# A change to a kernel

A Trainium2 kernel in raw Bass. Each change is traced through the code before it is run; then its result is given, and at the end why.

## The inputs

From the reference program:

~~~python
kernel_name = 'mk_early_fusion_embed_d1_tok_img768_r4_3b362c'
~~~

The reference program's inputs, by name, type and shape:

~~~text
x: float32 [8, 3, 128, 128]
x_txt: int32 [8, 128]
itok_BS_0_4999: int32 [8, 128]
mask_BS_i0_1: int32 [8, 128]
pos_BS: int32 [8, 128]
L0_tok_patch_w: float32 [192, 3, 16, 16]
L0_tok_patch_b: float32 [192]
L0_tok_ln_g: float32 [192]
L0_tok_ln_b: float32 [192]
L0_tok_qkv_w: float32 [192, 576]
L0_tok_qkv_b: float32 [576]
L0_tok_proj_w: float32 [192, 192]
L0_tok_proj_b: float32 [192]
L0_tok_ff1_w: float32 [192, 768]
L0_tok_ff1_b: float32 [768]
L0_tok_ff2_w: float32 [768, 192]
L0_tok_ff2_b: float32 [192]
L0_txt_word_table: float32 [30522, 192]
L0_txt_domain_table: float32 [1250, 128]
L0_txt_pos_table: float32 [128, 192]
L0_txt_type_table: float32 [2, 192]
L0_txt_proj_w: float32 [192, 128]
L0_txt_proj_b: float32 [192]
L0_txt_ln_gamma: float32 [192]
L0_txt_ln_beta: float32 [192]
L0_attn_ln1_g: float32 [192]
L0_attn_ln1_b: float32 [192]
L0_attn_attn_qkv_w: float32 [192, 576]
L0_attn_attn_qkv_b: float32 [576]
L0_attn_attn_proj_w: float32 [192, 192]
L0_attn_attn_proj_b: float32 [192]
L0_attn_ssm_qkv_w: float32 [192, 576]
L0_attn_ssm_qkv_b: float32 [576]
L0_attn_ssm_out_w: float32 [192, 192]
L0_attn_ssm_out_b: float32 [192]
L0_attn_ssm_ln_g: float32 [192]
L0_attn_ssm_ln_b: float32 [192]
L0_attn_out_w: float32 [192, 192]
L0_attn_out_b: float32 [192]
L0_attn_mlp_w1: float32 [192, 768]
L0_attn_mlp_b1: float32 [768]
L0_attn_mlp_w2: float32 [768, 192]
L0_attn_mlp_b2: float32 [192]
L0_attn_lnm_g: float32 [192]
L0_attn_lnm_b: float32 [192]
L0_ffn_gate_w: float32 [16, 192]
L0_ffn_shared_wg: float32 [2, 192, 768]
L0_ffn_shared_wu: float32 [2, 192, 768]
L0_ffn_shared_wd: float32 [2, 768, 192]
L0_ffn_wg: float32 [16, 192, 768]
L0_ffn_wu: float32 [16, 192, 768]
L0_ffn_wd: float32 [16, 768, 192]
~~~

## The kernel

This version passes the check below. Parts that the changes do not touch are left out, as marked.

~~~python
import numpy as np
import concourse.bass as bass
from concourse import mybir
from contextlib import ExitStack
F32 = mybir.dt.float32
I32 = mybir.dt.int32
U32 = mybir.dt.uint32
ALU = mybir.AluOpType
ACT = mybir.ActivationFunctionType
AX = mybir.AxisListType
B = 8
IMG = 64
TXT = 128
L = IMG + TXT
D = 192
DM = 128
DR = D - DM
REST = (slice(DR, DM), slice(0, DR))
FF = 768
FM = FF // 128
NH, DH = 12, 16
HG = NH // 4
NI = B * IMG
IT = NI // 128
PAIRS = B // 2
PT = 2 * L
TP = PT // 128
NT = PAIRS * TP
# ... lines 29 to 37 left out
HS = 32
UNITS = 6
GROUPS = PAIRS * HG
# ... lines 41 to 46 stand in the diff
DOWN_BANKS = (7, 5, 6)
CHUNKS = ((0, 0), (1, 0), (0, 1), (1, 1), (0, 2), (1, 2))
EARLY = 4
COLS = {}
_c = 0
for _name, _n in [("tok_ln_g", 2), ("tok_ln_b", 2), ("tok_ff1_b", FM), ("tok_ff2_b", 2), ("tok_q_b", HG),
                  ("tok_k_b", HG), ("tok_v_b", 2), ("tok_proj_b", 2), ("ln1_g", 2), ("ln1_b", 2), ("q_b", 3), ("k_b", 3),
                  ("attn_proj_b", 2), ("ssm_ln_g", 2), ("ssm_ln_b", 2),
                  ("lnm_g", 2), ("lnm_b", 2), ("mlp_b1", FM), ("iota", 1), ("kind", 1)]:
    COLS[_name] = _c
    _c += _n
NCOL = _c
# ... lines 59 to 64 left out
def build(nc, a, out):
    ctx = ExitStack()
    with ctx:
# ... lines 68 to 73 left out
        cols = sb("cols", [128, NCOL])
# ... lines 75 to 104 left out
        X = sb("X", [128, 2, NTOK])
        chosen = sb("chosen", [128, TOPK, NT, E_R])
        weight = sb("weight", [128, TOPK, NT])
        earlier = sb("earlier", [128, 128])
# ... lines 109 to 119 left out
        PS = ctx.enter_context(nc.psum_tensor("PS", [128, 8, 512], F32))
# ... lines 121 to 123 left out
        ld_txt = sem("ld_txt")
# ... lines 125 to 143 left out
        S = {n: sem(n) for n in names}
        scr = ExitStack()
        def tb(name, shape, dt=F32):
            return scr.enter_context(nc.sbuf_tensor(name, shape, dt))
        w_tff1 = tb("w_tff1", [128, 3, 3, 128])
        w_tff2 = tb("w_tff2", [128, FM, D])
        w_tproj = tb("w_tproj", [128, 3, 128])
# ... lines 151 to 153 left out
        y1T = tb("y1T", [128, 2, NI])
        words = tb("words", [128, B, D])
        aTA = tb("aTA", [128, 2, NI])
        ptA = tb("ptA", [128, HP, 128])
        w_patch = tb("w_patch", [128, FM, D])
# ... lines 159 to 170 stand in the diff
        pe_tab = tb("pe_tab", [128, 2, IMG])
        gam_txt = tb("gam_txt", [128, D])
        bet_txt = tb("bet_txt", [128, D])
        tq = tb("tq", [128, HG, NI])
        tk = tb("tk", [128, HG, NI])
        pA = tb("pA", [128, 2, NH, IMG])
        zA = tb("zA", [128, IT, D])
        oA = tb("oA", [128, IT, D])
        tv = tb("tv", [128, B, HP, DH + 1])
        mxA = tb("mxA", [128, NH])
        rcA = tb("rcA", [128, NH])
        pb2 = tb("pb2", [128, 2])
        ids = tb("ids", [128, 2, B], I32)
# ... lines 184 to 220 left out
        before = tb3("before", [128, NT, E_R])
# ... lines 222 to 245 left out
        def col(name, i=0, n=128):
            return cols[0:n, COLS[name] + i:COLS[name] + i + 1]
        def row(name, n=D):
            return rows[0:1, ROWS[name]:ROWS[name] + n]
        def values_at(p, s, kind, lo=0, hi=128, n=DH, count=1):
# ... lines 251 to 259 left out
        def head_rows(g, r, linear):
            first = (32 * (r // 2) if not linear else 64 + 32 * (r // 2)) if g == 2 else 64 * g + 32 * (r // 2)
# ... lines 262 to 275 left out
        def in_order(tile):
            def outer(eng, first, last):
                for i in range(first):
                    tile(i, i // 2, i % 2)
                rounds = (RT - first - last) // 2
                with eng.Fori(0, rounds) as r:
                    for k in range(2):
                        i = first + k
                        tile(r * 2 + i, r + i // 2, i % 2)
                for i in range(first + 2 * rounds, RT):
# ... lines 286 to 289 left out
        def _(sp):
            for dst, name in ((w_patch, "w_patch"), (patches, "patches")):
                sp.dma_start(dst[:, :, :], a[name]).then_inc(ld_patch, 16)
# ... lines 293 to 300 stand in the diff
            for dst, name in ((pe_tab, "pe_tab"), (w_tff2, "w_tff2"), (w_tv, "w_tv"), (w_tproj, "w_tproj")):
                sp.dma_start(dst[:, :, :], a[name]).then_inc(ld_tok, 16)
            sp.dma_start(b_ff2[:, :], a["b_ff2"]).then_inc(ld_tok, 16)
            for dst, name in ((w_qk, "w_qk"), (w_m1, "w_m1")):
                sp.dma_start(dst[:, :, :, :], a[name]).then_inc(ld_attn, 16)
            for dst, name in ((w_v, "w_v"), (w_so, "w_so"), (w_out, "w_out"), (w_pt, "w_pt"),
                              (w_m2, "w_m2"), (w_gate, "w_gate"), (rank, "rank")):
                sp.dma_start(dst[:, :, :], a[name]).then_inc(ld_attn, 16)
            for dst, name in ((causal, "causal"), (keep, "keep"), (parity, "parity"), (b_v, "b_v"), (b_so, "b_so"), (b_m2, "b_m2")):
# ... lines 310 to 316 stand in the diff
            sp.wait_ge(set_up, 3)
            sp.dma_start(x_slots.rearrange("(i p) d -> p i d", p=128),
                         zeros[:, :].rearrange("p (o d) -> p o d", o=1).broadcast_to([128, RT, D])).then_inc(S["zeroed"], 16)
            def load_weights(i, at, j):
                e = sp.value_load(expert[0:1, at], min_val=0, max_val=E_R - 1)
                sp.dma_start(w_rgu[:, j, :, :], a["wgu"][bass.ds(e, 1)].rearrange("o p c n -> p (o c) n")).then_inc(S[f"r_w{j}"], 16)
            sp.wait_ge(S["d_slot"], 2)
            for i in range(2):
                load_weights(i, slice(i, i + 1), i)
            sp.wait_ge(S["scattered"], 16 * TOPK * NT)
            def load(i, n, j):
                static = isinstance(i, int)
                at = slice(i, i + 1) if static else bass.ds(i, 1)
                if not static or i >= 2:
                    sp.wait_ge(S["r_xT"], i - 1)
                sp.dma_start(xs[:, j:j + 1, :], x_tiles[at].rearrange("o p d -> p o d")).then_inc(S[f"r_x{j}"], 16)
                if not static or i >= 2:
                    sp.wait_ge(S["r_u"], i - 1)
                    load_weights(i, at, j)
            in_order(load)(sp, 2, 1)
            for i in range(NT):
                sp.wait_ge(S["o_done"], i + 1)
                p, t = divmod(i, TP)
                if t == 0:
                    for k in range(2):
                        sp.dma_start(out[2 * p + k, 0:IMG, :], acc[IMG * k:IMG * k + IMG, i, :]).then_inc(stored, 16)
                else:
                    sp.dma_start(out[2 * p + t - 1, IMG:L, :], acc[:, i, :]).then_inc(stored, 16)
            sp.wait_ge(stored, 16 * 2 * B)
        @block.gpsimd
        def _(pool):
# ... lines 348 to 353 left out
            pool.memset(tv[:, :, :, DH:DH + 1], 1.0).then_inc(set_up, 1)
            def fetch(dst, table, j):
                for b in range(B):
                    pool.indirect_dma_start(dst[:, b, :], None, a[table],
# ... lines 358 to 365 left out
            def text_gain(b):
                pool.wait_ge(S["t_z"], b + 1)
# ... lines 368 to 374 stand in the diff
                if b >= 1:
                    text_gain(b - 1)
            text_gain(B - 1)
            pool.wait_ge(S["t_pm"], 4)
            pool.memset(va[:, :, DH:DH + 1], 1.0)
            pool.memset(va[:, :, DH + 1:HS], 0.0).then_inc(set_up, 1)
            pool.memset(sm[:, :, :], NEG).then_inc(set_up, 1)
            pool.memset(pb[:, :, :, SQ:PT], 0.0)
            for y, eps in enumerate((0.0, 1e-4)):
                ins = pool.memset(eps_sum[:, 12 * y:12 * y + 12], eps)
            ins.then_inc(set_up, 1)
            def norm_power(n, k, tiles):
                pool.wait_ge(S[f"p_ve{k}"], n + 1)
                pool.tensor_tensor(rs_in[:, tiles], ve_in[:, tiles], minus_half[:, 0:1].broadcast_to([128, tiles.stop - tiles.start]),
# ... lines 389 to 400 left out
            def phi(p, k):
                at = 4 * p + k + 1
                chunk = 1 + k // 2
                half = slice(0, 128) if k < 2 else slice(DR, 128)
# ... lines 405 to 414 left out
                if k % 2:
                    pool.tensor_tensor(km[half, chunk, :], km[half, chunk, :], e, ALU.add).then_inc(S["phi"], 1)
                else:
                    pool.tensor_tensor(rt[half, :], rt[half, :], e, ALU.add).then_inc(S["phi_s"], 1)
                    pool.wait_ge(S["phi_s"], 2 * p + k // 2 + 1)
                    for odd in range(2):
                        ins = pool.tensor_tensor(qm[half, odd, chunk, :], rt[half, :],
                                                 parity[half, 2 + odd:3 + odd].broadcast_to([n, PT]), ALU.mult)
                    ins.then_inc(S["phi"], 1)
# ... lines 424 to 430 left out
            for q in range(PAIRS + 1):
# ... lines 432 to 444 left out
                if q == 0:
                    pool.wait_ge(S["p_z"], B + IT)
# ... lines 447 to 490 left out
        def _(act):
# ... lines 492 to 494 left out
            for k in range(2):
                act.wait_ge(S["t_dT"], k + 1)
                act.activation(domT[:, 4 * k:4 * k + 4, :], PS[:, 6 + k, :].rearrange("p (b t) -> p b t", b=4), ACT.Copy).then_inc(S["t_dc"], 1)
            def gelu_tanh(base):
                for m in range(FM):
                    bank = m % 4 if base == 0 else 2 + m % 4
                    act.wait_ge(S["a_ff1"], base + m + 1)
                    act.activation(h1T[:, m, :], PS[:, bank, :], ACT.Gelu_apprx_tanh, bias=col("tok_ff1_b", m)
                                   ).then_inc(S["a_h"], 1)
            gelu_tanh(0)
            act.wait_ge(S["a_ff2"], 2)
            act.activation(y1T[:, 1, :], PS[:, 5, :], ACT.Identity, bias=col("tok_ff2_b", 1)).then_inc(S["a_y"], 1)
            for g in range(HG):
# ... lines 508 to 516 stand in the diff
                               ACT.Copy).then_inc(S["a_at"], 1)
            for i in range(IT):
                act.wait_ge(S["a_sub"], i + 1)
# ... lines 520 to 523 left out
                act.activation(ptA[:, :, :].rearrange("p h q -> p (h q)"),
                               PS[:, 4:6, :].rearrange("p a b -> p (a b)")[:, 0:HP * 128], ACT.Copy).then_inc(S["a_ptc"], 1)
# ... lines 526 to 529 left out
            def text_out(n):
                act.wait_ge(S["p_zT"], n + 1)
                for c in range(2):
                    seqs = X[:, c, :].rearrange("p (b s) -> p b s", s=L)
# ... lines 534 to 551 stand in the diff
                               scale=parity[rows, 0:1]).then_inc(S["q_even"], 1)
            def keys_out(chunk, bank, rows):
                act.activation(km[rows, chunk, :], PS[rows, bank, 0:PT], ACT.Identity, bias=cols[rows, COLS["k_b"] + chunk:COLS["k_b"] + chunk + 1]
                               ).then_inc(S["k_out"], 1)
            def exponents(p, k, bank, rows):
                c = COLS["q_b" if k % 2 == 0 else "k_b"] + 1 + k // 2
# ... lines 558 to 561 left out
                act.activation(ee[rows, k % 2, :], PS[rows, bank, 0:PT], ACT.Exp, bias=cols[rows, c:c + 1]).then_inc(S["phi_e"], 1)
            def project_out(p, k, banks):
                a, b = banks
# ... lines 565 to 576 left out
            def weights_out(u, hh):
# ... lines 578 to 580 left out
                act.activation(pts[:, hh, :], PS[:, 2, 0:PT], ACT.Copy).then_inc(S["pT_out"], 1)
# ... lines 582 to 588 left out
            def group_out(G, y):
# ... lines 590 to 592 left out
                act.activation(o_raw[:, y, :], PS[:, 3 + y, 0:PT], ACT.Copy).then_inc(S[("o_soft", "o_lin")[y]], 1)
            def attention_out(p):
# ... lines 595 to 598 left out
                act.activation(aoX[:, 1, :], flat[:, 0:2 * PT], ACT.Copy).then_inc(S["aT_out"], 1)
                act.activation(aoX[:, 0, 0:PT], flat[:, 2 * PT:3 * PT], ACT.Copy).then_inc(S["aT_out"], 1)
                act.activation(mix[DR:128, :], flat[DR:128, 3 * PT:4 * PT], ACT.Copy).then_inc(S["aT_out"], 1)
            def linear_turned(p):
                act.wait_ge(S["z1_mm"], p + 1)
                act.activation(zX[:, 1, :], PS[:, 7, 0:PT], ACT.Copy).then_inc(S["z1_out"], 1)
                act.activation(mix[0:DR, :], PS[0:DR, 6, 0:PT], ACT.Copy).then_inc(S["z1_out"], 1)
# ... lines 606 to 610 left out
            def gelu(p):
                for m in range(FM):
# ... lines 613 to 615 left out
                    act.activation(hT[:, m, :], PS[:, UP_BANKS[m], 0:PT], ACT.Gelu, bias=col("mlp_b1", m)).then_inc(S["up_out"], 1)
            def inputs_turned(p):
                act.wait_ge(S["c_x3T"], p + 1)
                act.activation(X[:, :, PT * p:PT * p + PT], PS[:, 6:8, 0:PT], ACT.Copy).then_inc(S["c_x3s"], 1)
            def step(q, j):
# ... lines 621 to 624 left out
                if j == 1 and q == 0:
                    act.wait_ge(S["fold_mm"], 2)
                    act.activation(w_po[:, 0, :], PS[:, 5, 0:D], ACT.Copy).then_inc(S["fold_a"], 1)
                    act.activation(w_po[DR:128, 2, :], PS[DR:128, 6, 0:D], ACT.Copy).then_inc(S["fold_a"], 1)
# ... lines 629 to 656 left out
                elif j == 5:
                    inputs_turned(p)
            act.wait_ge(set_up, 6)
# ... lines 660 to 665 stand in the diff
            def silu(first, last):
                for n in range(first, last + 1):
                    act.wait_ge(S["e_up"], n + 1)
# ... lines 669 to 671 left out
            def silu_loop(first, rounds):
                with act.Fori(0, rounds) as r:
                    for k in range(2):
                        act.wait_ge(S["e_up"], r * 2 + (first + k + 1))
                        act.wait_ge(S["e_gu"], r * 2 + (first + k - 1))
                        act.activation(sg[:, (first + k) % 2, :], PS[:, (first + k) % 2, :], ACT.Silu).then_inc(S["e_sg"], 1)
            def table_of(function, place):
                act.activation(carrier_a[:, place:place + 1], minus_half[:, 0:1], function)
# ... lines 680 to 708 left out
            def results_out(i, n, j):
# ... lines 710 to 712 left out
                act.activation(ys[:, j, :], PS[:, 4 + j, 0:D], ACT.Copy).then_inc(S["r_ye"], 1)
# ... lines 714 to 729 left out
        def _(dve):
# ... lines 731 to 733 left out
            def link(ins, alone=False):
                links[0] += 1
                ins.then_inc(vs, 1)
                dve.wait_ge(vs, links[1] + links[0])
                if alone:
                    carry()
# ... lines 740 to 744 left out
            dve.tensor_scalar(phi_b[:, :], cols[:, COLS["q_b"]:COLS["q_b"] + 6], 1e-4, None, ALU.add)
# ... lines 746 to 748 left out
            for i in range(IT):
                dve.wait_ge(S["a_rs"], i + 1)
                dve.tensor_scalar(zA[:, i, :], PS[:, i, 0:D], mv[:, i, 0:1], rs[:, i:i + 1], ALU.subtract, ALU.mult
                                  ).then_inc(S["a_z"], 1)
            dve.wait_ge(ld_tok, 7 * 16)
# ... lines 754 to 769 stand in the diff
                    dve.wait_ge(gathered[2 + b // 4], 64)
                dve.tensor_tensor(words[:, b, :], PS[:, 6 + b // 2 % 2, D * (b % 2):D * (b % 2) + D], words[:, b, :], ALU.add
                                  ).then_inc(S["t_rd"], 1)
                dve.wait_ge(S["t_rd"], b + 1)
                statistics(words[:, b, :], b, 1e-12, stT[:, :], mvT, veT).then_inc(S["t_ve"], 1)
            def text_norm(b):
# ... lines 776 to 797 stand in the diff
                link(dve.reduce_max(mxA[:, :].rearrange("p (r g) -> p r g", r=4), sc, AX.X))
                if i >= 2:
                    dve.wait_ge(S["a_pT"], i - 1)
                dve.tensor_tensor(pA[:, i % 2, :, :].rearrange("p (r g) k -> p r g k", r=4), sc,
                                  mxA[:, :].rearrange("p (r g o) -> p r g o", r=4, o=1).broadcast_to([128, 4, HG, IMG]),
# ... lines 803 to 805 left out
            def z_in(t):
                return zA[:, t, :] if t < IT else words[:, t - IT, :]
            def norm_statistics(src, tiles, done):
                for t in tiles:
                    ins = dve.bn_stats(st_in[:, t, :], src(t))
                link(ins, True)
                for t in tiles:
                    ins = dve.bn_aggr(mv_in[:, t, :], st_in[:, t, :])
                link(ins)
                at = slice(tiles[0], tiles[-1] + 1)
                dve.tensor_scalar(ve_in[:, at], mv_in[:, at, 1], 1e-5, None, ALU.add).then_inc(S[done], 1)
            def norm_apply(src, dst, tiles, n, ready, done):
                dve.wait_ge(S[ready], n + 1)
                for t in tiles:
                    dve.tensor_scalar(dst(t), src(t), mv_in[:, t, 0:1], rs_in[:, t:t + 1], ALU.subtract, ALU.mult
                                      ).then_inc(S[done], 1)
            def in_h(t):
                return h_sb[:, t, :]
            def in_acc(t):
# ... lines 825 to 846 stand in the diff
                    dve.wait_ge(S["a_on"], i)
                rc = rcA[:, :].rearrange("p (a k o) -> p a k o", a=2, o=1)
                link(dve.reciprocal(rc, o[:, :, :, DH:DH + 1]))
                dve.tensor_tensor(oA[:, i, :].rearrange("p (a k e) -> p a k e", a=2, e=DH), o[:, :, :, 0:DH],
                                  rc.broadcast_to([128, 2, HP, DH]), ALU.mult).then_inc(S["a_on"], 1)
            dve.wait_ge(S["a_pb"], 3)
            for c in range(2):
# ... lines 854 to 859 stand in the diff
                    k = (i * VB + kind_of) * NH
                    dve.memset(va[at:at + 1, k:k + NH, DH:DH + 1], n)
                k = (i * VB + V2T) * NH
                dve.memset(va[0:CH, k:k + NH, 0:DH + 1], 0.0)
            dve.wait_ge(ld_attn, 15 * 16)
            link(dve.tensor_scalar(q_be[:, :], cols[:, COLS["q_b"]:COLS["q_b"] + 3], parity[:, 0:1], None, ALU.mult))
            dve.tensor_tensor(const_b[:, :], cols[:, COLS["attn_proj_b"]:COLS["attn_proj_b"] + 2],
                              cols[:, COLS["ssm_ln_b"]:COLS["ssm_ln_b"] + 2], ALU.add).then_inc(S["set_b"], 1)
            dve.wait_ge(S["set_b"], 1)
            dve.tensor_copy(const_all[:, :, :], const_b[:, :].rearrange("p (c o) -> p c o", o=1).broadcast_to([128, 2, 128]))
            dve.tensor_scalar(w_po[:, 1, :], w_out[:, 1, :], col("ssm_ln_g", 1), None, ALU.mult)
            dve.tensor_scalar(w_po[0:DR, 2, :], w_out[0:DR, 2, :], col("ssm_ln_g", 0, DR), None, ALU.mult).then_inc(S["set_b"], 1)
# ... lines 872 to 893 left out
            def phi_linear(p, k, bank, rows):
                c = 1 + k // 2 + 3 * (k % 2)
                dst = km[rows, 1 + k // 2, :] if k % 2 else rt[rows, :]
                if k % 2 == 0 and 4 * p + k >= 2:
                    dve.wait_ge(S["phi"], 4 * p + k - 1)
                dve.tensor_scalar(dst, PS[rows, bank, 0:PT], phi_b[rows, c:c + 1], 1e-4, ALU.add, ALU.max).then_inc(S["phi_r"], 1)
# ... lines 900 to 923 left out
            def statistics_of(src, done):
                for t in range(TP):
                    ins = dve.bn_stats(st[:, t, :], src(t))
                link(ins, True)
                for t in range(TP):
                    ins = dve.bn_aggr(mv[:, t, :], st[:, t, :])
                link(ins)
                dve.tensor_scalar(ve[:, 0:TP], mv[:, 0:TP, 1], 1e-5, None, ALU.add).then_inc(S[done], 1)
            def normalised(src, dst, p, ready, done):
                dve.wait_ge(S[ready], p + 1)
                for t in range(TP):
                    dve.tensor_scalar(dst(t), src(t), mv[:, t, 0:1], rs[:, t:t + 1], ALU.subtract, ALU.mult).then_inc(S[done], 1)
# ... lines 936 to 939 left out
            def in_acc(p):
# ... lines 941 to 1089 left out
            for k in range(TOPK):
                top, first, hot = r1[:, 2 + k, :], r1[:, 0, :], chosen[:, k, :, :]
# ... lines 1092 to 1111 left out
            for t in range(NT):
                dst = before[:, t + 1, :] if t + 1 < NT else count[:, :]
# ... lines 1114 to 1146 left out
            def add_routed(s, done=None):
                dve.wait_ge(S[f"fetched{s}"], 16 * TOPK * 4)
                for k in range(TOPK):
                    for t in range(4 * s, 4 * s + 4):
                        ins = dve.scalar_tensor_tensor(acc[:, t, :], yg[k][:, t, :], weight[:, k, t:t + 1], acc[:, t, :],
                                                       ALU.mult, ALU.add)
                        if k == TOPK - 1 and done is not None:
                            ins.then_inc(S[done], 1)
# ... lines 1155 to 1168 left out
        def _(pe):
            def accumulate(dst, pairs):
                for k, (lhs, rhs) in enumerate(pairs):
                    mm = pe.matmul(dst, lhs, rhs, start=(k == 0), stop=(k == len(pairs) - 1))
                return mm
            def turn_split(low, high, src):
                pe.transpose(low, src[:, 0:DM], ident[:, :])
                return pe.transpose(high, src[:, DR:D], ident[:, :])
# ... lines 1177 to 1181 left out
            for i in range(IT):
                accumulate(PS[:, i, 0:D], [(patches[:, j, 128 * i:128 * i + 128], w_patch[:, j, :]) for j in range(FM)]
# ... lines 1184 to 1189 left out
            for i in range(IT):
                pe.wait_ge(S["a_z"], i + 1)
                at = slice(128 * i, 128 * i + 128)
                turn_split(PS[:, 4, at], PS[:, 5, at], zA[:, i, :]).then_inc(S["a_zT"], 1)
# ... lines 1194 to 1201 stand in the diff
                    mm = accumulate(PS[:, 6 + k % 2, D * (b % 2):D * (b % 2) + D],
                                    [(domT[:, b, :], w_txt[:, :]), (place_hot[:, b, :], w_pos[:, :]), (kind_hot[:, b, :], w_kind[:, :])])
                mm.then_inc(S["t_pm"], 1)
            def in_pairs(w, k, x, a, b, done):
                pe.matmul(PS[:, a, :], w[:, k, 0, :], x[:, 0, :], start=True, stop=False, skip_group_check=True)
                pe.matmul(PS[:, b, :], w[:, k, 1, :], x[:, 1, :], start=True, stop=False, skip_group_check=True)
                pe.matmul(PS[:, a, :], w[DR:128, k, 2, :], x[DR:128, 1, :], start=False, stop=True, skip_group_check=True
                          ).then_inc(S[done], 1)
                pe.matmul(PS[:, b, :], w[0:DR, k, 2, :], x[0:DR, 0, :], start=False, stop=True, skip_group_check=True
                          ).then_inc(S[done], 1)
            def tok_up(src, base, bank0):
                for k in range(3):
# ... lines 1214 to 1224 stand in the diff
                    mm = pe.matmul(PS[:, 4 + c, :], w_tff2[:, m, DR * c:DR * c + 128], h1T[:, m, :], start=(m == 0), stop=(m == FM - 1),
# ... lines 1226 to 1233 stand in the diff
                    pe.wait_ge(S["a_q"], 1)
# ... lines 1235 to 1254 stand in the diff
                for w in range(2):
                    at = 128 * i + IMG * w
                    for r in range(4):
                        for g in range(HG):
                            mm = pe.matmul(PS[IMG * w:IMG * w + IMG, r, IMG * g:IMG * g + IMG],
                                           tq[32 * r:32 * r + DH, g, at:at + IMG], tk[32 * r:32 * r + DH, g, at:at + IMG],
                                           start=True, stop=True)
                mm.then_inc(S["a_s"], 1)
            def img_turn_outputs(i):
                pe.wait_ge(S["a_on"], i + 1)
                turn_split(PS[:, 7, 256:384], PS[:, 7, 384:512], oA[:, i, :]).then_inc(S["a_oT"], 1)
# ... lines 1266 to 1271 stand in the diff
                if i + 1 < IT:
                    img_scores(i + 1)
                pe.wait_ge(S["a_exp"], i + 1)
                if i >= 1:
                    pe.wait_ge(S["a_ptc"], i)
                for k in range(HP):
                    mm = pe.transpose(PS[:, 4 + k // 4, 128 * (k % 4):128 * (k % 4) + 128],
                                      pA[:, i % 2, 2 * k:2 * k + 2, :].rearrange("p h k -> p (h k)"), ident[:, :])
                mm.then_inc(S["a_pT"], 1)
# ... lines 1281 to 1286 stand in the diff
                        for half in range(2):
                            keys = slice(64 * half, 64 * half + 64)
                            mm = pe.matmul(PS[IMG * w:IMG * w + IMG, 6 + half, (DH + 1) * k:(DH + 1) * (k + 1)],
                                           ptA[keys, k, IMG * w:IMG * w + IMG], tv[keys, 2 * i + w, k, :], start=True, stop=True)
# ... lines 1291 to 1293 left out
            for c in range(2):
                pe.matmul(PS[:, 2 + c, :], w_tproj[:, c, :], aTA[:, c, :], start=True, stop=False, skip_group_check=True)
            for c, rows_c in enumerate(REST):
                pe.matmul(PS[:, 2 + c, :], w_tproj[rows_c, 2, :], aTA[rows_c, 1 - c, :], start=False, stop=True, skip_group_check=True
                          ).then_inc(S["a_pj"], 1)
            def turn_text(n):
                pe.wait_ge(S["p_z"], 4 * n + 4)
                if n >= 1:
                    pe.wait_ge(S["p_xn"], n)
                for b in range(4 * n, 4 * n + 4):
# ... lines 1304 to 1313 stand in the diff
                at = slice(128 * i, 128 * i + 128)
                for m in range(FM):
                    if i == 0:
                        pe.wait_ge(S["a_h"], FM + m + 1)
                    pe.matmul(PS[:, 6 + i % 2, 0:D], h1T[:, m, at], w_tff2[:, m, :], start=(m == 0), stop=False, skip_group_check=True)
# ... lines 1319 to 1330 stand in the diff
                pe.matmul(PS[:, a, 0:PT], w_qk[:, k, 0, :], X[:, 0, at], start=True, stop=False, skip_group_check=True)
                pe.matmul(PS[:, b, 0:PT], w_qk[:, k, 1, :], X[:, 1, at], start=True, stop=False, skip_group_check=True)
                pe.matmul(PS[:, a, 0:PT], w_qk[DR:128, k, 2, :], X[DR:128, 1, at], start=False, stop=True, skip_group_check=True
                          ).then_inc(S["pj_mm"], 1)
                pe.matmul(PS[:, b, 0:PT], w_qk[0:DR, k, 2, :], X[0:DR, 0, at], start=False, stop=True, skip_group_check=True
                          ).then_inc(S["pj_mm"], 1)
            def project_values(p, s, banks):
                a, b = banks
                first = PT * p + L * s
                head, tail = slice(first, first + 128), slice(first + CH, first + L)
                pe.matmul(PS[:, a, 0:2 * D], X[:, 0, head], w_v[:, 0, :], start=True, stop=False, skip_group_check=True)
                pe.matmul(PS[:, b, 0:2 * D], X[:, 1, tail], w_v[:, 1, :], start=True, stop=False, skip_group_check=True)
                pe.matmul(PS[:, a, 0:2 * D], X[DR:128, 1, head], w_v[DR:128, 2, :], start=False, stop=True, skip_group_check=True
                          ).then_inc(S["v_mm"], 1)
                pe.matmul(PS[:, b, 0:2 * D], X[0:DR, 0, tail], w_v[0:DR, 2, :], start=False, stop=True, skip_group_check=True
# ... lines 1346 to 1356 left out
            def scores(q, j):
                g, odd = divmod(j, 2)
                first = PT * q
# ... lines 1360 to 1373 left out
            def linear_scores(q, j):
                g, s = divmod(j, 2)
                first = L * s
# ... lines 1377 to 1454 left out
            def state_out(p):
# ... lines 1456 to 1458 left out
                for t in range(TP):
                    rows = (slice(DR, 128), slice(0, DR))[t % 2]
                    mm = pe.matmul(PS[:, 5 + t, 0:D], half_of(x, 1 - t % 2, t)[rows, :], w_so[rows, 2, :], start=False, stop=True,
                                   skip_group_check=True)
# ... lines 1463 to 1495 left out
            def fold():
                pe.wait_ge(S["set_b"], 2)
                for n, (bank, lo, k) in enumerate(((5, 0, slice(0, 128)), (6, DR, slice(128, D)))):
                    pe.matmul(PS[lo:128, bank, 0:D], w_pt[:, 0, k], w_out[:, 0, :], start=True, stop=False, skip_group_check=True)
                    pe.matmul(PS[lo:128, bank, 0:D], w_pt[DR:128, 1, k], w_out[DR:128, 2, :], start=False, stop=True,
                              skip_group_check=True).then_inc(S["fold_mm"], 1)
# ... lines 1502 to 1594 left out
            def step(q, j):
# ... lines 1596 to 1619 left out
                third_filler(q, j)
                G = 3 * q + j // 2 - 1
                if j % 2 == 0 and 0 <= G < GROUPS:
# ... lines 1623 to 1632 stand in the diff
            pe.wait_ge(S["phi_r"], 2)
            for q in range(PAIRS):
                for j in range(UNITS):
                    step(q, j)
            def up_units(first, last):
                for n in range(first, last + 1):
# ... lines 1639 to 1708 left out
            def turn_tokens(n, j):
                pe.wait_ge(S[f"r_x{j}"], n * 16 + 16)
                turn_split(PS[:, 6 + j, 0:128], PS[:, 6 + j, 128:256], xs[:, j, :]).then_inc(S["r_xT"], 1)
# ... lines 1712 to 1718 left out
            def up(i, n, j):
# ... lines 1720 to 1722 left out
                def dst(k, m):
                    return PS[:, 2 * k + m // 4, 128 * (m % 4):128 * (m % 4) + 128]
                for k, read in enumerate(("r_sg", "r_h")):
                    if not static or i >= 1:
                        pe.wait_ge(S[read], i)
                    for m in range(FM):
                        pe.matmul(dst(k, m), w_rgu[:, j, k, 128 * m:128 * m + 128], xt[:, j, k, :], start=(m % 4 == 0), stop=False,
                                  skip_group_check=True)
# ... lines 1731 to 1747 left out
def layout(i):
# ... lines 1749 to 1765 left out
    def both(v):
        return np.stack([v[0:DM], v[DR:]], 1)
# ... lines 1768 to 1775 left out
    tqkv, tb = i["L0_tok_qkv_w"], i["L0_tok_qkv_b"]
# ... lines 1777 to 1779 left out
    a["w_tv"] = np.ascontiguousarray(both(turned(tqkv[:, 2 * D:])))
    proj = np.ascontiguousarray(turned(i["L0_tok_proj_w"].T).T)
    a["w_tproj"] = np.ascontiguousarray(pairs(np.stack([proj[:, 0:DM], proj[:, DR:]], 1))[:, 0])
# ... lines 1783 to 1789 stand in the diff
    w1, b1 = i["L0_attn_attn_qkv_w"], i["L0_attn_attn_qkv_b"]
    w2, b2 = i["L0_attn_ssm_qkv_w"], i["L0_attn_ssm_qkv_b"]
    parts = [w[:, k * D:k * D + D] for w in (w1, w2) for k in (0, 1)]
    q, k, q2, k2 = parts
    a["w_qk"] = pairs(np.stack([q[:, 0:DM], k[:, 0:DM], q2[:, 0:DM], k2[:, 0:DM], np.concatenate([q[:, DM:], q2[:, DM:]], 1),
                                np.concatenate([k[:, DM:], k2[:, DM:]], 1)], 1))
    a["w_v"] = halves(np.concatenate([w1[:, 2 * D:], w2[:, 2 * D:]], 1))
    a["w_so"], a["w_out"] = halves(i["L0_attn_ssm_out_w"]), halves(i["L0_attn_out_w"])
    a["w_pt"] = np.ascontiguousarray(halves(np.ascontiguousarray(i["L0_attn_attn_proj_w"].T))[:, 0:3:2])
    a["w_m1"] = pairs(i["L0_attn_mlp_w1"].reshape(D, FM, 128))
    a["w_m2"] = chunks(i["L0_attn_mlp_w2"], 128)
    a["b_v"] = shared_rows(np.concatenate([b1[2 * D:], b2[2 * D:]]))
    a["b_so"], a["b_m2"] = shared_rows(i["L0_attn_ssm_out_b"]), shared_rows(i["L0_attn_mlp_b2"])
    gate = i["L0_ffn_gate_w"].T
    a["w_gate"] = np.ascontiguousarray(np.stack([gate[0:DM], gate[DR:]], 1))
    v = {"tok_ff1_b": (i["L0_tok_ff1_b"], 128), "tok_q_b": (spread(tb[0:D]).reshape(-1), 128),
         "tok_k_b": (spread(tb[D:2 * D]).reshape(-1), 128), "mlp_b1": (i["L0_attn_mlp_b1"], 128)}
    v = {n: vec(*x) for n, x in v.items()}
# ... lines 1808 to 1814 stand in the diff
        x, y = b1[k * D:k * D + D], b2[k * D:k * D + D]
        v[n] = np.stack([x[0:DM], y[0:DM], np.concatenate([x[DM:], y[DM:]])], 1)
    a["cols"] = np.ascontiguousarray(np.concatenate([v[n] for n in COLS], 1))
    r = {"patch_b": i["L0_tok_patch_b"], "out_b": i["L0_attn_out_b"]}
    a["rows"] = np.concatenate([r[n] for n in ROWS])[None]
    a["word_table"], a["domain_table"] = i["L0_txt_word_table"], i["L0_txt_domain_table"]
    a["ids"] = np.ascontiguousarray(np.stack([i["itok_BS_0_4999"].T, i["x_txt"].T], 1))
    for n, g, u in (("wgu", "wg", "wu"), ("shared_gu", "shared_wg", "shared_wu")):
        g, u = i["L0_ffn_" + g], i["L0_ffn_" + u]
        a[n] = np.ascontiguousarray(np.stack([g[:, 0:DM], u[:, DR:], np.concatenate([u[:, 0:DR], g[:, DM:]], 1)], 2))
    for n in ("wd", "shared_wd"):
        a[n] = np.ascontiguousarray(i["L0_ffn_" + n].reshape(-1, FM, 128, D).transpose(0, 2, 1, 3))
    a["ident"] = np.eye(128, dtype=f)
    a["earlier"] = np.triu(np.ones((128, 128), f), 1)
    a["steps"] = np.ascontiguousarray(np.broadcast_to(np.arange(NT, dtype=f) * f(128), (128, NT)))
    even = (np.arange(128) // DH % 2 == 0).astype(f)
    a["parity"] = np.ascontiguousarray(np.stack([even * f(DH ** -0.5), (1 - even) * f(DH ** -0.5), even, 1 - even], 1))
# ... lines 1832 to 1855 left out
~~~

## The check

Each version is built for the chip and then run in the instruction-level simulator with its race detector on. The run must end, and the outputs must be finite and agree with the reference within bounds. A version can fail by a data race, a semaphore race, a deadlock, NaN or inf, wrong values, a read of memory that it has not written, or a refusal by the build. The simulator fills memory that was never written with NaN and refuses most reads of bytes that still belong to an earlier tile.

## Change 1, to the kernel above

~~~diff
--- before.py
+++ after.py
@@ -41,6 +41,7 @@
 HP = NH // 2
 TURNED_HEADS = [4 * (k % HG) + k // HG for k in list(range(0, NH, 2)) + list(range(1, NH, 2))]
 WARM = 18
+VB0 = 4 * HP * DH
 VA, V2A, VT, V2T, VI = range(5)
 VB = 5
 UP_BANKS = (5, 6, 7, 5, 6, 7)
@@ -159,12 +160,13 @@
         patches = tb("patches", [128, FM, NI])
         place = tb("place", [128, B * TXT], I32)
         place_hot = tb("place_hot", [128, B, TXT])
-        kind = tb("kind", [3, B * TXT], I32)
-        kind_hot = tb("kind_hot", [3, B, TXT])
+        kind = tb("kind", [2, B * TXT], I32)
+        kind_hot = tb("kind_hot", [2, B, TXT])
         dom = tb("dom", [128, B, 128])
         w_txt = tb("w_txt", [128, D])
         w_pos = tb("w_pos", [128, D])
-        w_kind = tb("w_kind", [3, D])
+        w_kind = tb("w_kind", [2, D])
+        b_kind = tb("b_kind", [2, D])
         domT = tb("domT", [128, B, 128])
         w_tqk = tb("w_tqk", [128, HG, 3, 128])
         w_tv = tb("w_tv", [128, 2, D])
@@ -293,8 +295,8 @@
             for dst, name in ((ident, "ident"), (cols, "cols"), (rows, "rows")):
                 sp.dma_start(dst[:, :], a[name]).then_inc(ld_const, 16)
             sp.dma_start(place[:, :], a["place"].broadcast_to([128, B * TXT])).then_inc(ld_txt, 16)
-            sp.dma_start(kind[:, :], a["kind"].broadcast_to([3, B * TXT])).then_inc(ld_txt, 16)
-            for dst, name in ((w_txt, "w_txt"), (w_pos, "w_pos"), (w_kind, "w_kind"), (gam_txt, "gam_txt"), (bet_txt, "bet_txt")):
+            sp.dma_start(kind[:, :], a["kind"].broadcast_to([2, B * TXT])).then_inc(ld_txt, 16)
+            for dst, name in ((w_txt, "w_txt"), (w_pos, "w_pos"), (w_kind, "w_kind"), (b_kind, "b_kind"), (gam_txt, "gam_txt"), (bet_txt, "bet_txt")):
                 sp.dma_start(dst[:, :], a[name]).then_inc(ld_txt, 16)
             sp.dma_start(w_tff1[:, :, :, :], a["w_tff1"]).then_inc(ld_tok, 16)
             sp.dma_start(w_tqk[:, :, :, :], a["w_tqk"]).then_inc(ld_tok, 16)
@@ -310,7 +312,7 @@
                 sp.dma_start(dst[:, :], a[name]).then_inc(ld_attn, 16)
             for dst, name in ((earlier, "earlier"), (steps, "steps"), (tile_no, "tile_no")):
                 sp.dma_start(dst[:, :], a[name]).then_inc(ld_moe, 16)
-            sp.wait_ge(S["p_zT"], 2 + IT)
+            sp.wait_ge(S["p_zT"], 4)
             for e in range(E_S):
                 sp.dma_start(w_sgu[:, e, :, :], a["shared_gu"][e]).then_inc(ld_moe, 16)
                 sp.dma_start(w_sdn[:, e, :, :], a["shared_wd"][e]).then_inc(ld_moe, 16)
@@ -368,7 +370,7 @@
                 pool.tensor_tensor(words[:, b, :], words[:, b, :], gam_txt[:, :], ALU.mult).then_inc(S["t_g"], 1)
                 pool.wait_ge(S["t_g"], b + 1)
                 pool.tensor_tensor(h_sb[:, IT + b, :], words[:, b, :], bet_txt[:, :], ALU.add).then_inc(S["h_txt"], 1)
-            pool.wait_ge(ld_txt, 7 * 16)
+            pool.wait_ge(ld_txt, 8 * 16)
             for b in range(B):
                 pool.wait_ge(S["t_ve"], b + 1)
                 pool.tensor_tensor(rsT[:, b:b + 1], veT[:, b:b + 1], minus_half[:, 0:1], ALU.pow).then_inc(S["t_rs"], 1)
@@ -508,9 +510,10 @@
                 act.wait_ge(S["a_mm"], 2 * g + 2)
                 act.activation(tk[:, g, :], PS[:, (2 * g) % 4 + 1, :], ACT.Identity, bias=col("tok_k_b", g)).then_inc(S["a_k"], 1)
             act.activation(carrier_a[:, 14:15], minus_half[:, 0:1], ACT.Exp)
-            act.wait_ge(S["a_vmm"], 1)
-            act.activation(tv[:, 0:4, :, 0:DH], PS[:, 6, 0:4 * 96].rearrange("p (w k e) -> p w k e", w=4, e=DH), ACT.Copy
-                           ).then_inc(S["a_v"], 1)
+            for k in range(2):
+                act.wait_ge(S["a_vmm"], k + 1)
+                act.activation(tv[:, 4 * k:4 * k + 4, :, 0:DH], PS[:, 4 + k, 0:VB0].rearrange("p (w k e) -> p w k e", w=4, e=DH), ACT.Copy
+                               ).then_inc(S["a_v"], 1)
             def outputs_out(i):
                 act.wait_ge(S["a_oT"], i + 1)
                 act.activation(aTA[:, :, 128 * i:128 * i + 128], PS[:, 7, 256:512].rearrange("p (c t) -> p c t", c=2),
@@ -534,18 +537,17 @@
                     ins = act.activation(seqs[:, 4 * n:4 * n + 4, IMG:L], PS[:, c, :].rearrange("p (b s) -> p b s", b=4),
                                          ACT.Identity, bias=col("ln1_b", c), scale=col("ln1_g", c))
                 ins.then_inc(S["p_xn"], 1)
-            def images_out(i):
-                act.wait_ge(S["p_zT"], 2 + i + 1)
+            def images_out(i, n, banks):
+                act.wait_ge(S["p_zT"], 2 + min(i, 1) + 1)
                 for c in range(2):
                     seqs = X[:, c, :].rearrange("p (b s) -> p b s", s=L)
-                    ins = act.activation(seqs[:, 2 * i:2 * i + 2, 0:IMG], PS[:, 2 * (i % 2) + c, 0:128].rearrange("p (b s) -> p b s", b=2),
+                    ins = act.activation(seqs[:, 2 * i:2 * i + 2 * n, 0:IMG], PS[:, banks[c], 0:128 * n].rearrange("p (b s) -> p b s", s=IMG),
                                          ACT.Identity, bias=col("ln1_b", c), scale=col("ln1_g", c))
                 ins.then_inc(S["p_xn"], 1)
+            gelu_tanh(FM)
             text_out(0)
-            gelu_tanh(FM)
             text_out(1)
-            for i in range(IT):
-                images_out(i)
+            images_out(0, 1, (0, 1))
             def even_queries(p, chunk, bank, rows):
                 act.wait_ge(S["q_odd"], 2 * p + chunk // 2 + 1)
                 act.activation(qm[rows, 0, chunk, :], PS[rows, bank, 0:PT], ACT.Identity, bias=q_be[rows, chunk:chunk + 1],
@@ -660,6 +662,7 @@
             act.wait_ge(S["set_b"], 1)
             project_out(0, 0, (5, 6))
             project_out(0, 1, (3, 4))
+            images_out(1, 3, (2, 7))
             for q in range(PAIRS):
                 for j in range(UNITS):
                     step(q, j)
@@ -754,16 +757,15 @@
             for c in range(2):
                 ins = dve.tensor_scalar(pe_tab[:, c, :], pe_tab[:, c, :], col("tok_ln_b", c), None, ALU.add)
             link(ins)
+            dve.wait_ge(ld_txt, 8 * 16)
+            dve.tensor_scalar(place_hot[:, :, :].rearrange("p b t -> p (b t)"), place[:, :], col("iota"), None, ALU.is_equal)
+            dve.tensor_scalar(kind_hot[:, :, :].rearrange("p b t -> p (b t)"), kind[:, :], col("kind", 0, 2), None, ALU.is_equal)
+            dve.tensor_tensor(w_kind[:, :], w_kind[:, :], b_kind[:, :], ALU.add).then_inc(S["t_hot"], 1)
             dve.wait_ge(S["a_zT"], IT)
             for c in range(2):
                 dve.scalar_tensor_tensor(xT[:, c, :].rearrange("p (b s) -> p b s", s=IMG),
                                          PS[:, 4 + c, :].rearrange("p (b s) -> p b s", s=IMG), col("tok_ln_g", c),
                                          pe_tab[:, c:c + 1, :].broadcast_to([128, B, IMG]), ALU.mult, ALU.add).then_inc(S["a_x"], 1)
-            dve.wait_ge(ld_txt, 7 * 16)
-            dve.tensor_scalar(place_hot[:, :, :].rearrange("p b t -> p (b t)"), place[:, :], col("iota"), None, ALU.is_equal
-                              ).then_inc(S["t_hot"], 1)
-            link(dve.tensor_scalar(kind_hot[:, :, :].rearrange("p b t -> p (b t)"), kind[:, :], col("kind", 0, 3), None, ALU.is_equal))
-            dve.memset(kind_hot[0:1, :, :], 1.0).then_inc(S["t_hot"], 1)
             def text_sum(b):
                 if b % 2 == 0:
                     dve.wait_ge(S["t_pm"], b // 2 + 1)
@@ -776,22 +778,23 @@
                 dve.wait_ge(S["t_rs"], b + 1)
                 dve.tensor_scalar(words[:, b, :], words[:, b, :], mvT[:, b, 0:1], rsT[:, b:b + 1], ALU.subtract, ALU.mult
                                   ).then_inc(S["t_z"], 1)
-            for b in range(4):
-                text_sum(b)
+            def text_sums(*seqs):
+                for b in seqs:
+                    text_sum(b)
+            def text_norms(*seqs):
+                for b in seqs:
+                    text_norm(b)
+            text_sums(0, 1)
             dve.wait_ge(S["a_ff2"], 1)
             dve.tensor_scalar(y1T[:, 0, :], PS[:, 4, :], col("tok_ff2_b", 0), None, ALU.add).then_inc(S["a_y"], 1)
-            for b in range(4):
-                text_norm(b)
+            text_sums(2, 3)
+            text_norms(0, 1)
             for g in range(HG):
                 dve.wait_ge(S["a_mm"], 2 * g + 1)
                 dve.tensor_scalar(tq[:, g, :], PS[:, (2 * g) % 4, :], col("tok_q_b", g), DH ** -0.5, ALU.add, ALU.mult
                                   ).then_inc(S["a_q"], 1)
-            for b in range(4, B):
-                text_sum(b)
-            dve.wait_ge(S["a_vmm"], 2)
-            dve.tensor_copy(tv[:, 4:8, :, 0:DH], PS[:, 7, 0:4 * 96].rearrange("p (w k e) -> p w k e", w=4, e=DH)).then_inc(S["a_v"], 1)
-            for b in range(4, B):
-                text_norm(b)
+            text_sums(4, 5)
+            text_norms(2, 3)
             def less_maximum(i):
                 dve.wait_ge(S["a_s"], i + 1)
                 sc = PS[:, 0:4, 0:HG * IMG].rearrange("p r (g k) -> p r g k", k=IMG)
@@ -825,22 +828,24 @@
                 return acc[:, tile_of(t), :]
             text_tiles = range(IT, IT + B)
             less_maximum(0)
+            text_sums(6, 7)
             dve.wait_ge(S["a_pb"], 2)
-            dve.tensor_tensor(pb2[:, :], PS[:, 4:6, HP * 128 - 512], cols[:, COLS["tok_proj_b"]:COLS["tok_proj_b"] + 2], ALU.add
+            dve.wait_ge(S["a_v"], 2)
+            dve.tensor_tensor(pb2[:, :], PS[:, 4:6, VB0], cols[:, COLS["tok_proj_b"]:COLS["tok_proj_b"] + 2], ALU.add
                               ).then_inc(S["a_pb"], 1)
             for i in range(IT):
                 if i + 1 < IT:
                     dve.wait_ge(S["a_sub"], i + 1)
                     less_maximum(i + 1)
                 if i == 0:
+                    text_norms(4, 5, 6, 7)
+                elif i == 1:
                     dve.wait_ge(S["h_txt"], B)
                     norm_statistics(in_h, text_tiles, "p_ve1")
-                elif i == 1:
+                elif i == 2:
                     norm_apply(in_h, in_acc, text_tiles, 0, "p_rs1", "p_x")
                     dve.wait_ge(S["p_x"], B)
                     norm_statistics(in_acc, text_tiles, "p_ve2")
-                elif i == 2:
-                    norm_apply(in_acc, z_in, text_tiles, 0, "p_rs2", "p_z")
                 dve.wait_ge(S["a_o"], i + 1)
                 o = PS[:, 6:8, 0:HP * (DH + 1)].rearrange("p a (k e) -> p a k e", e=DH + 1)
                 if i >= 1:
@@ -854,6 +859,7 @@
                 dve.wait_ge(S["a_pj"], c + 1)
                 dve.scalar_tensor_tensor(y1T[:, c, :], PS[:, 2 + c, :], pb2[:, c:c + 1], xT[:, c, :],
                                          ALU.add, ALU.add).then_inc(S["a_x1"], 1)
+            norm_apply(in_acc, z_in, text_tiles, 0, "p_rs2", "p_z")
             dve.wait_ge(set_up, 6)
             for i in range(4):
                 for kind_of, at, n in ((VA, 0, 1.0 + CH), (VT, 0, 1.0 + CH), (VI, CH, 2.0 * CH)):
@@ -1194,8 +1200,8 @@
             def text_terms(k):
                 if k < 2:
                     pe.wait_ge(S["t_dc"], k + 1)
-                    pe.wait_ge(S["t_hot"], 2)
-                    pe.wait_ge(ld_txt, 7 * 16)
+                    pe.wait_ge(S["t_hot"], 1)
+                    pe.wait_ge(ld_txt, 8 * 16)
                 else:
                     pe.wait_ge(S["t_rd"], 2 * k - 2)
                 for b in (2 * k, 2 * k + 1):
@@ -1214,11 +1220,10 @@
                     if k == 2:
                         pe.wait_ge(S["a_h"], base + 2)
                     in_pairs(w_tff1, k, src, bank0 + 2 * k % 4, bank0 + 2 * k % 4 + 1, "a_ff1")
+            text_terms(0)
             pe.wait_ge(ld_tok, 7 * 16)
             pe.wait_ge(S["a_x"], 2)
             tok_up(xT, 0, 0)
-            text_terms(0)
-            text_terms(1)
             for m in range(FM):
                 pe.wait_ge(S["a_h"], m + 1)
                 for c in range(2):
@@ -1226,8 +1231,7 @@
                                    skip_group_check=True)
                     if m == FM - 1:
                         mm.then_inc(S["a_ff2"], 1)
-            text_terms(2)
-            text_terms(3)
+            text_terms(1)
             pe.wait_ge(S["a_y"], 2)
             for g in range(HG):
                 if g == 2:
@@ -1235,20 +1239,25 @@
                     pe.wait_ge(S["a_k"], 1)
                 in_pairs(w_tqk, g, y1T, (2 * g) % 4, (2 * g) % 4 + 1, "a_mm")
             for c in range(2):
-                pe.matmul(PS[:, 4 + c, HP * 128 - 512:HP * 128 - 511], w_tproj[:, c, :], col("tok_v_b", c), start=True, stop=False,
+                pe.matmul(PS[:, 4 + c, VB0:VB0 + 1], w_tproj[:, c, :], col("tok_v_b", c), start=True, stop=False,
                           skip_group_check=True)
             for c, rows_c in enumerate(REST):
-                pe.matmul(PS[:, 4 + c, HP * 128 - 512:HP * 128 - 511], w_tproj[rows_c, 2, :],
+                pe.matmul(PS[:, 4 + c, VB0:VB0 + 1], w_tproj[rows_c, 2, :],
                           cols[rows_c, COLS["tok_v_b"] + 1 - c:COLS["tok_v_b"] + 2 - c],
                           start=False, stop=True, skip_group_check=True).then_inc(S["a_pb"], 1)
-            pe.wait_ge(S["t_rd"], B)
             for k in range(2):
                 for w in range(4 * k, 4 * k + 4):
                     for half in range(2):
-                        mm = accumulate(PS[64 * half:64 * half + 64, 6 + k, 96 * (w % 4):96 * (w % 4) + 96],
-                                        [(y1T[:, 0, IMG * w:IMG * w + IMG], w_tv[:, 0, 96 * half:96 * half + 96]),
-                                         (y1T[DR:128, 1, IMG * w:IMG * w + IMG], w_tv[DR:128, 1, 96 * half:96 * half + 96])])
+                        pe.matmul(PS[64 * half:64 * half + 64, 4 + k, 96 * (w % 4):96 * (w % 4) + 96], y1T[:, 0, IMG * w:IMG * w + IMG],
+                                  w_tv[:, 0, 96 * half:96 * half + 96], start=(w % 4 == 0), stop=False, skip_group_check=True)
+            for k in range(2):
+                for w in range(4 * k, 4 * k + 4):
+                    for half in range(2):
+                        mm = pe.matmul(PS[64 * half:64 * half + 64, 4 + k, 96 * (w % 4):96 * (w % 4) + 96],
+                                       y1T[DR:128, 1, IMG * w:IMG * w + IMG], w_tv[DR:128, 1, 96 * half:96 * half + 96],
+                                       start=False, stop=True, skip_group_check=True)
                 mm.then_inc(S["a_vmm"], 1)
+            text_terms(2)
             def img_scores(i):
                 if i >= 1:
                     pe.wait_ge(S["a_sub"], i)
@@ -1266,6 +1275,7 @@
             pe.wait_ge(S["a_q"], HG)
             pe.wait_ge(S["a_k"], HG)
             img_scores(0)
+            text_terms(3)
             pe.wait_ge(S["a_v"], 2)
             pe.wait_ge(S["a_pb"], 3)
             for i in range(IT):
@@ -1281,6 +1291,8 @@
                 if i >= 1:
                     img_turn_outputs(i - 1)
                     pe.wait_ge(S["a_at"], i)
+                else:
+                    pe.wait_ge(S["t_rd"], B)
                 pe.wait_ge(S["a_ptc"], i + 1)
                 for k in range(HP):
                     for w in range(2):
@@ -1304,10 +1316,9 @@
                     at = slice(128 * (b % 4), 128 * (b % 4) + 128)
                     mm = turn_split(PS[:, 0, at], PS[:, 1, at], words[:, b, :])
                 mm.then_inc(S["p_zT"], 1)
-            turn_text(0)
             pe.wait_ge(S["a_x1"], 2)
             tok_up(y1T, FM, 2)
-            turn_text(1)
+            turn_text(0)
             for i in range(IT):
                 if i >= 2:
                     pe.wait_ge(S["h_img"], i - 1)
@@ -1319,12 +1330,16 @@
                 pe.matmul(PS[:, 6 + i % 2, 0:128], y1T[:, 0, at], ident[:, :], start=False, stop=False, skip_group_check=True)
                 pe.matmul(PS[:, 6 + i % 2, 128:D], y1T[DR:128, 1, at], ident[DR:128, DR:128], start=False, stop=True, skip_group_check=True
                           ).then_inc(S["a_hmm"], 1)
+                if i == 1:
+                    turn_text(1)
+            def turn_images(first, last, banks):
+                for i in range(first, last + 1):
+                    pe.wait_ge(S["p_z"], B + i + 1)
+                    at = slice(128 * (i - first), 128 * (i - first) + 128)
+                    mm = turn_split(PS[:, banks[0], at], PS[:, banks[1], at], zA[:, i, :])
+                mm.then_inc(S["p_zT"], 1)
             pe.wait_ge(S["p_xn"], 2)
-            for i in range(IT):
-                if i >= 2:
-                    pe.wait_ge(S["p_xn"], 2 + i - 1)
-                pe.wait_ge(S["p_z"], B + i + 1)
-                turn_split(PS[:, 2 * (i % 2), 0:128], PS[:, 2 * (i % 2) + 1, 0:128], zA[:, i, :]).then_inc(S["p_zT"], 1)
+            turn_images(0, 0, (0, 1))
             def project(p, k, banks):
                 at = slice(PT * p, PT * p + PT)
                 a, b = banks
@@ -1623,10 +1638,12 @@
                     turn_heads(G)
             pe.wait_ge(set_up, 6)
             pe.wait_ge(ld_attn, 15 * 16)
-            pe.wait_ge(S["p_xn"], 2 + IT)
+            pe.wait_ge(S["p_xn"], 3)
             project(0, 0, (5, 6))
             project(0, 1, (3, 4))
+            turn_images(1, 3, (2, 7))
             project_values(0, 0, (0, 1))
+            pe.wait_ge(S["p_xn"], 4)
             project_values(0, 1, (2, 7))
             pe.wait_ge(S["v_out"], 4)
             pe.wait_ge(S["phi_e"], 2)
@@ -1783,7 +1800,8 @@
     a["b_ff2"] = shared_rows(i["L0_tok_ff2_b"])
     a["place"], a["kind"] = (np.ascontiguousarray(i[n].reshape(1, -1)) for n in ("pos_BS", "mask_BS_i0_1"))
     a["w_pos"] = i["L0_txt_pos_table"]
-    a["w_kind"] = np.ascontiguousarray(np.concatenate([i["L0_txt_proj_b"][None], i["L0_txt_type_table"]], 0))
+    a["w_kind"] = i["L0_txt_type_table"]
+    a["b_kind"] = np.ascontiguousarray(np.broadcast_to(i["L0_txt_proj_b"], (2, D)))
     a["w_txt"] = np.ascontiguousarray(i["L0_txt_proj_w"].T)
     a["gam_txt"] = np.ascontiguousarray(np.broadcast_to(i["L0_txt_ln_gamma"], (128, D)))
     a["bet_txt"] = np.ascontiguousarray(np.broadcast_to(i["L0_txt_ln_beta"], (128, D)))
@@ -1808,7 +1826,7 @@
     for n in ("ln_g", "ln_b", "ff2_b", "proj_b"):
         v["tok_" + n] = both(i["L0_tok_" + n])
     v["tok_v_b"] = both(turned(tb[2 * D:]))
-    v["iota"], v["kind"] = np.arange(128, dtype=f)[:, None], np.arange(-1, 127, dtype=f)[:, None]
+    v["iota"], v["kind"] = np.arange(128, dtype=f)[:, None], np.arange(128, dtype=f)[:, None]
     for n in ("ln1_g", "ln1_b", "attn_proj_b", "ssm_ln_g", "ssm_ln_b", "lnm_g", "lnm_b"):
         v[n] = both(i["L0_attn_" + n])
     for n, k in (("q_b", 0), ("k_b", 1)):
~~~

### Trace

1. The diff by hunk:
   - Constant `VB0 = 4 * HP * DH` = 4·6·16 = 384.
   - `kind`, `kind_hot`, `w_kind` go from 3 rows to 2; new tile `b_kind` [2,192].
   - SP: eight `ld_txt` DMAs; the shared-weight loads wait for `p_zT` 4.
   - Pool: waits for `ld_txt` 8*16.
   - ACT: copies both value halves from banks 4 and 5; `images_out(i, n, banks)`; `gelu_tanh(FM)` precedes `text_out(0)`; `images_out(1, 3, (2, 7))` follows `project_out`.
   - DVE: one-hots move ahead of `xT`; text sums and norms are spread out; `pb2` is read at column 384; the last text `norm_apply` follows the `a_x1` writes.
   - PE: `text_terms` moved; values go to banks 4, 5 with shared starts; text and image turns regrouped.
   - Host: `w_kind`, `b_kind`, and the `kind` column as 0..127.

2. Are the new text operands right? `ld_txt` gets place, kind and six more DMAs: 8·16 = 128, matched by all three waits. `kind_hot` row r is `kind == r`, r = 0, 1, and the old rows 1 and 2 used the same two values. Exactly one row is hot, so adding `proj_b` to both rows adds it once, replacing the old row of ones. `w_kind += b_kind` starts at partition 0 for all operands and follows the DMA wait. `t_hot` now rises once, on the third of three DVE instructions. VectorE is a strict FIFO on the Trainium skill's PSUM page, so that completion covers `place_hot` and `kind_hot`; PE waits for `t_hot` 1.

3. Does early `text_terms(0)` deadlock? It waits for `t_dc` 1, `t_hot` 1, `ld_txt`. DVE reaches `t_hot` after `ld_tok`, before needing `a_zT`, and PE has already issued `a_zT`. ACT's copy of bank 6 ends with `t_dc` 1, so the bank is free.

4. Text banks 6 and 7, the later trips. `text_terms(1)` takes bank 7 after `t_dc` 2. `text_terms(2)` takes bank 6 after `t_rd` 2 (sequences 0, 1 read). `text_terms(3)` takes bank 7 after `t_rd` 4. DVE issues sums (0,1), `y1T`, (2,3), norms (0,1), the queries, sums (4,5), norms (2,3), `less_maximum(0)`, sums (6,7). Sums (4,5) need `t_pm` 3, which follows the values on PE. Sums (6,7) need `t_pm` 4, which follows `img_scores(0)`. None waits for a later DVE action.

5. Can Pool block those norms? Pool does pow(b), then `text_gain(b - 1)`, which waits for `t_z` b. Norm 1 needs pow(1), before gain(0). Norm 3 needs pow(3), after gain(1), whose `t_z` 2 is met. Norm 7 needs pow(7), after gain(5), whose `t_z` 6 is met by norm 5. No cycle.

6. The removed `pe.wait_ge(S["t_rd"], B)` guarded values in banks 6 and 7. Values are now in 4 and 5, and the wait reappears at i = 0 before outputs enter 6 and 7. DVE runs sums (6,7) before `less_maximum(1)`, so it is reached.

7. Values in banks 4 and 5. `a_y` 2 shows both ff2 banks evacuated. The `tok_v_b` group at column 384 finishes before the value matmuls. Does `start=(w % 4 == 0)` spoil anything? For each half it clears bits on its own 64 partitions; w = 1..3 find clear bits and overwrite; the second loop adds to set bits. Per the skill's PSUM page a start clears bits and not data, so column 384 keeps its sum. Columns 0:384 do not touch it.

8. Is the `pb2` read in banks 4:6 clear of other engines? DVE waits for `a_pb` 2 and `a_v` 2, so PE's value writes and ACT's two copies are done. PE's next write there, the `pA` transposes, follows `a_pb` 3. In banks 4 and 5, ACT's copy of bank 4 after `a_vmm` 1 overlaps only PE writes to bank 5. Its view is 384 = 4·6·16, matching `tv[:, 4k:4k+4, :, 0:DH]`.

9. Text layer norm. i = 0 does norms 4 to 7; i = 1 waits for `h_txt` 8 and raises `p_ve1`; i = 2 applies, waits for `p_x` 8, raises `p_ve2`; the last application follows `a_x1`. `words` is rewritten only after Pool's reads ended at `h_txt` 8. The image statistics use other tile indices.

10. PE then runs `tok_up(y1T, FM, 2)`; its k = 2 trip needs two gelus, and ACT now does gelu first. `turn_text(0)` needs `p_z` 4 from DVE, which is past `a_x1`. `turn_text(1)` comes after i = 1 and needs `p_xn` 1 from `text_out(0)`. The i = 2 trip needs `h_img` 1, later on DVE, which does not need `turn_text`. The order closes.

11. Image turns: `p_zT` goes 1, 2 (text), 3 (tile 0), 4 (tiles 1..3); the waits are 3, 4 and SP's 4. `p_xn` goes 1, 2, 3, 4, with PE waits 2, 3, 4. `images_out(1, 3)` writes sequences 2:8, six blocks of 64 from columns 0:384. `project(0, k)` and `project_values(0, 0)` read sequences 0 and 1 or only 0, ready at `p_xn` 3. `project_values(0, 1)` reuses banks 2 and 7 only after `p_xn` 4. ACT reaches `images_out(1, 3)` after two `project_out` calls whose matmuls precede `turn_images(1, 3)`.

12. Could `project(0, 0, (5, 6))` hit bank 6 while DVE still reads image tile 2 there? It now waits only for `p_xn` 3, hence `p_z` 9, where 12 was implied earlier. For bank 7 and tile 3 the first writer is `turn_images(1, 3, (2, 7))`, which waits for `p_z` 10. If DVE computes all `h_img` before the first image `p_z`, it is ordered. The DVE lines for that are left out; the printed helpers handle tiles as a group, but this is not proof.

13. `b_kind` adds 768 bytes per partition to the scratch, and later scratch tiles shift. The total and overlay lines are left out. SP's `p_zT` 4 still follows every `zA` and `words` turn, and Pool's `t_pm` 4 now comes later than before.

14. No printed line shows a fault. The riskiest access is PE's write to banks 6 and 7 after the weakened `p_xn` wait, closed through `p_z` if the image norms run as one group. Next is the shared-start value accumulation, closed by `start=(w % 4 == 0)`. The forecast is a pass, with the remaining risk a bank conflict or a space refusal.

Verdict before the run: it passes the check (chance of passing: 77 in 100).

### Result

The version passed the check. It also gave the right result on a Trainium2 chip.

## Why change 1 passed

A near version failed with a data race:

~~~text
PsumBankConflict: PSUM bank conflict (core 0): DVE READ(PS) and the earlier Activation READ(PS) both use PSUM bank 4, partitions 0-31, and nothing orders them: the earlier instruction is Activation instruction #15 and engine DVE is only synchronized with Activation instructions through #13.
Prior Instruction I-795 : ACT Activation wait:S[a_vmm]>=1 out=[dt.float32@tv_set:[[816, 128], [17, 24], [1, 16]]] in=[dt.float32@PS_set+2048:[[4096, 128], [1, 384]], 0, 1, 0] func=ActivationFunctionType.Copy  update:S[a_v]++1
[cut]
~~~

From that version to this one:

~~~diff
--- before.py
+++ after.py
@@ -831,4 +831,5 @@
             text_sums(6, 7)
             dve.wait_ge(S["a_pb"], 2)
+            dve.wait_ge(S["a_v"], 2)
             dve.tensor_tensor(pb2[:, :], PS[:, 4:6, VB0], cols[:, COLS["tok_proj_b"]:COLS["tok_proj_b"] + 2], ALU.add
                               ).then_inc(S["a_pb"], 1)
~~~

The easiest place to break is the `pb2` read. This change moves the value sums from banks 6 and 7 to banks 4 and 5, so ScalarE's copies `PS[:, 4 + k, 0:VB0]` now read the banks that hold `pb2`'s inputs at column 384.

The added `dve.wait_ge(S["a_v"], 2)` keeps it right. Each copy raises `a_v` once, so a count of 2 means that both have finished.

The near version lacks only that line. `a_pb` 2 comes from matmuls that precede the values on PE. `less_maximum(0)` rests on `a_k`, whose increments precede both copies on ScalarE, and `t_pm` 4 comes from `text_terms(3)`, which PE issues before its own wait for `a_v` 2. The message says the same: DVE is synchronized through Activation instruction #13, while the copy, #15, waits on `a_vmm` and reads at element 2048 = 4·512, 384 elements. Its partner named there is a DVE read of bank 4, likely the `pb2` instruction.

The columns differ, but the rule goes by bank and quadrant. The message applies it, and the Trainium skill's PSUM page counts two reads as a collision.

In the kernel before the change `pb2` read `HP * 128 - 512` = 256 in banks 4 and 5, while the value copies read bank 6 (on ScalarE) and bank 7 (on VectorE).

The trace in hindsight. The forecast was right. Step 8 decided it: it names `a_pb` 2 and `a_v` 2 and concludes that both ScalarE copies are done before `pb2` is read. The near version shows that `a_pb` 2 alone does not give this. Step 14 ranked other accesses as riskier.

Recounted: 8·16 = 128, `VB0` = 384, six blocks of 64 = 384 columns, `p_z` 9 against 12, 192·4 = 768 bytes.

Step 12 rested on left-out DVE lines for the image norms, step 10 on them for `h_img`, step 13 on left-out space lines. The pass settles these doubts for the simulator: no bank conflict, no deadlock and no space refusal. The chip run adds only a right result.

To carry over. When a change moves matmul results into a PSUM bank that another engine still reads at other columns, check that a semaphore orders every pair of engines on that bank and quadrant, two reads included. A wait on the producing matmuls does not cover another engine's copy.
